# A change to a kernel

A Trainium2 kernel in raw Bass. Each change is traced through the code before it is run; then its result is given, and at the end why.

## The inputs

From the reference program:

~~~python
kernel_name = 'mk_seq_postln_d1_jaxref_r4_b829c3'
~~~

The reference program's inputs, by name, type and shape:

~~~text
L0_attn_x: float32 [8, 512, 256]
L0_attn_norm1_w: float32 [256]
L0_attn_norm1_b: float32 [256]
L0_attn_gate_w: float32 [256, 512]
L0_attn_gate_b: float32 [512]
L0_attn_state_w: float32 [256, 256]
L0_attn_state_b: float32 [256]
L0_attn_out_w: float32 [256, 256]
L0_attn_out_b: float32 [256]
L0_attn_norm2_w: float32 [256]
L0_attn_norm2_b: float32 [256]
L0_attn_mlp_w1: float32 [256, 1024]
L0_attn_mlp_b1: float32 [1024]
L0_attn_mlp_w2: float32 [1024, 256]
L0_attn_mlp_b2: float32 [256]
L0_ffn_ln_gamma: float32 [256]
L0_ffn_ln_beta: float32 [256]
L0_ffn_abel_w: float32 [256, 256]
L0_ffn_abel_b: float32 [256]
L0_ffn_moe_gate_w: float32 [256, 8]
L0_ffn_moe_gate_b: float32 [8]
L0_ffn_ew1: float32 [8, 256, 512]
L0_ffn_eb1: float32 [8, 512]
L0_ffn_ew2: float32 [8, 512, 256]
L0_ffn_eb2: float32 [8, 256]
L0_ffn_gens: float32 [3, 256, 256]
L0_ffn_gc_w: float32 [512, 1]
L0_ffn_gc_b: float32 [1]
~~~

## The kernel

This version passes the check below. Parts that the changes do not touch are left out, as marked.

~~~python
import concourse.bass as bass
from concourse import mybir
from contextlib import ExitStack
F32 = mybir.dt.float32
BF16 = mybir.dt.bfloat16
I32 = mybir.dt.int32
U32 = mybir.dt.uint32
ALU = mybir.AluOpType
ACT = mybir.ActivationFunctionType
AX = mybir.AxisListType
P = 128
BATCHES, TOKENS, D = 8, 512, 256
KC = D // P
TT = TOKENS // P
HID = 1024
HC = HID // P
# ... lines 17 to 52 left out
def phase_a(nc, t, kept, scratch, added):
# ... lines 54 to 59 left out
    with ctx:
# ... lines 61 to 83 left out
        mlp_b1 = sb("mlp_b1", [P, HC])
# ... lines 85 to 93 left out
        mlp_w2 = sb("mlp_w2", [P, 2, HC, D], BF16)
# ... lines 95 to 106 left out
        weights = [(gate_w, "gate_w", KC, 2 * D), (state_w, "state_w", KC, D), (out_w, "out_w", KC, D),
                   (mlp_w1, "mlp_w1", KC, HID), (mlp_w2, "mlp_w2", HC, D)]
# ... lines 109 to 131 left out
        xn2_s = sb("xn2_s", [P, 2, KC, TOKENS], BF16)
# ... lines 133 to 135 left out
        h_s = shared[:, 0:4096].bitcast(BF16).rearrange("p (s k n) -> p s k n", s=2, k=HC)
# ... lines 137 to 201 left out
        z2T_done, xn2_r, xn2_head, xn2_tail = [sem(n) for n in ("z2T_done", "xn2_r", "xn2_head", "xn2_tail")]
# ... lines 203 to 411 left out
        def _(act):
# ... lines 413 to 498 left out
            def gelus(j, ks):
                for k in ks:
                    act.wait_ge(m_done, HC * j + k + 1)
                    wait(act, h_tail, HC * j + k + 1 - HR)
                    nc.scalar.activation(hf[:, k % HR], bank[5 + (2 + k) % 3][:, :], ACT.Gelu,
                                         bias=mlp_b1[:, k:k + 1]).then_inc(hf_r, 1)
                    act.wait_ge(hf_r, HC * j + k + 1)
# ... lines 506 to 523 left out
            for i in range(BATCHES):
# ... lines 525 to 532 left out
                if i > 0:
# ... lines 534 to 536 left out
                    gelus(i - 1, range(2, HC - 1))
                    if i >= LAG:
                        branch_gelus(i - LAG)
                    gelus(i - 1, (HC - 1,))
# ... lines 541 to 557 left out
            gelus(LAST, range(2, HC))
# ... lines 559 to 569 left out
        def _(dve):
# ... lines 571 to 762 left out
            def norm2_split(j):
                dve.wait_ge(xn2_r, 2 * j + 2)
                wait(dve, m_done, HC * j)
                split(xn2_s, xn2[:, :, :], xn2_head, xn2_tail, j)
# ... lines 767 to 782 left out
            def gelu_tail(j, k):
                dve.wait_ge(h_head, HC * j + k + 1)
# ... lines 785 to 850 left out
                after_mark()
                wait(dve, sent[j % 2], 16 * 2 * TT * (j // 2))
                nc.vector.tensor_copy(rows[:, j % 2, :, FIRST:FIRST + 1].bitcast(I32),
                                      topi[:, :, 0:1]).then_inc(first_r, 1)
                nc.vector.tensor_tensor(td[:, j * TT:(j + 1) * TT], top[:, :, 1], top[:, :, 0], ALU.subtract)\
                    .then_inc(gap_r, 1)
                mark(nc.vector.tensor_copy(topf[:, :, :].rearrange("p r n -> p n r"), topi[:, :, 0:2]))
            def one_hots(j):
                after_mark()
                mark(*[nc.vector.tensor_tensor(
                    oh[:, r, j % 2 * TT:j % 2 * TT + TT],
                    iota8[:, :].rearrange("p (a e) -> p a e", a=1).to_broadcast([P, TT, NE]),
                    topf[:, r].rearrange("p (n a) -> p n a", a=1).to_broadcast([P, TT, NE]), ALU.is_equal)
                    for r in range(2)])
            def picks(j):
                after_mark()
                wait(dve, rank_done, j)
                nc.vector.tensor_tensor(picked[:, :, :], oh[:, 0, j % 2 * TT:j % 2 * TT + TT], oh[:, 1, j % 2 * TT:j % 2 * TT + TT],
                                        ALU.add).then_inc(picked_r, 1)
            def count_on(j):
                dve.wait_ge(picked_r, j + 1)
                mark(nc.vector.reduce_sum(picked_sum[:, :], picked[:, :, :].rearrange("p n e -> p e n"), AX.X))
                after_mark()
                wait(dve, rank_done, j)
                nc.vector.tensor_tensor(seen[:, (j + 1) % 2], seen[:, j % 2], picked_sum[:, :], ALU.add)\
                    .then_inc(seen_r, 1)
            def places(j):
                dve.wait_ge(rank_done, j + 1)
                link(nc.vector.tensor_tensor(
                    prod[:, :, :, :].rearrange("p r n e -> p r (n e)"),
                    bank[3 if j == LAST else 4][:, 0:TT * NE].rearrange("p (a m) -> p a m", a=1).to_broadcast([P, 2, TT * NE]),
                    oh[:, :, j % 2 * TT:j % 2 * TT + TT].rearrange("p r n e -> p r (n e)"), ALU.mult))
                link(nc.vector.reduce_sum(posf[:, :, :].rearrange("p r n -> p (r n)"),
                                          prod[:, :, :, :].rearrange("p r n e -> p (r n) e"), AX.X))
                nc.vector.tensor_copy(pos[:, :, j * TT:(j + 1) * TT], posf[:, :, :]).then_inc(pos_r, 1)
            def dots(j, ns=range(TT)):
                wait(dve, part_r, TT * j)
                for n in ns:
                    dve.wait_ge(gelu_r, TT * j + n + 1)
                    nc.vector.scalar_tensor_tensor(scrap[:, n], abel[j % 2][:, n, 0:D], -1.0, gc1_row[:, :], ALU.mult,
                                                   ALU.mult, accum_out=abel[j % 2][:, n, D:DG]).then_inc(part_r, 1)
            def weigh(j):
                at = slice(j * TT, (j + 1) * TT)
                def tag(c):
                    return rows[:, j % 2, :, c]
                dve.wait_ge(gap_exp, j + 1)
                link(nc.vector.tensor_scalar(wv[:, :], td[:, at], 1.0, None, ALU.add))
                link(nc.vector.reciprocal(wv[:, :], wv[:, :]))
                wait(dve, sent[j % 2], 16 * 2 * TT * (j // 2))
                nc.vector.tensor_tensor(tag(SECOND_W), td[:, at], wv[:, :], ALU.mult).then_inc(weight_r, 1)
                dve.wait_ge(weight_r, 2 * j + 1)
                nc.vector.tensor_tensor(tag(MORE_W), wv[:, :], tag(SECOND_W), ALU.subtract).then_inc(weight_r, 1)
            def sums(j, ns=range(TT)):
                wait(dve, abx_stored, 16 * j)
                for n in ns:
                    nc.vector.scalar_tensor_tensor(abx[:, n], v[:, n], rs3[:, 0, n:n + 1], abel[j % 2][:, n, 0:D],
                                                   ALU.mult, ALU.add).then_inc(abx_r, 1)
            def routed(j, gj):
                for k in range(3):
                    gelu_tail(gj, k)
                if gj + 2 < BATCHES:
                    norm1_stats(gj + 2, gj % 2)
                gelu_tail(gj, 3)
                if j >= 0:
                    z4_tails(j)
                for k in range(4, HC - 2):
                    gelu_tail(gj, k)
                if gj + 2 < BATCHES:
                    norm1_rows(gj + 2, gj % 2)
                gelu_tail(gj, HC - 2)
                if j >= 0:
                    logit_rows(j)
                    tops(j)
                    top_indices(j)
                    top_floats(j)
                    one_hots(j)
                    picks(j)
                gelu_tail(gj, HC - 1)
                if j >= 0:
                    dots(j)
# ... lines 931 to 940 stand in the diff
                    routed(j, i - 1)
                else:
                    pair_sum()
                    norm1(1, 1)
                deltas(i)
                if i == 0:
                    token_weights()
                    weight_tails((3,))
                scans(i, j)
                if i == 0:
                    turn_matrix()
                if i < LAST:
                    norm1_split(i + 1)
                if i == 0:
                    weight_tails((4,))
                if i == 1:
                    turned_biases()
                if i == LAST:
                    w1_tails((0,))
                norm2(i)
                if i > 0:
                    branch_sum(i - 1, 1 - i % 2, 0)
                if j >= 0:
                    weigh(j)
                    places(j)
                    count_on(j)
                norm2_rows(i)
                if i == 0:
                    gate_column()
                if i > 0:
                    branch_sum(i - 1, 1 - i % 2, 1)
                    norm3(i - 1)
            def picked_of(j):
                tops(j)
                top_indices(j)
                top_floats(j)
                one_hots(j)
                picks(j)
            def dot_and_sum(n):
                dots(LAST, (n,))
                sums(LAST, (n,))
            norm2_split(LAST)
            norm3_rows(LAST - 1)
            w1_tails((1, 2))
            gelu_tail(LAST, 0)
            gelu_tail(LAST, 1)
            w1_tails((3,))
            gelu_tail(LAST, 2)
            gelu_tail(LAST, 3)
            z4_tails(LAST - 1)
            w1_tails((4,))
            gelu_tail(LAST, 4)
            gelu_tail(LAST, 5)
            w1_tails((5,))
            gelu_tail(LAST, 6)
            gelu_tail(LAST, 7)
            logit_rows(LAST - 1)
            picked_of(LAST - 1)
            dots(LAST - 1)
            sums(LAST - 1)
            weigh(LAST - 1)
            places(LAST - 1)
            count_on(LAST - 1)
            w1_tails((6,))
            branch_sum(LAST, LAST % 2, 0)
            w1_tails((7,))
            branch_sum(LAST, LAST % 2, 1)
            norm3(LAST)
            w2_tails((0,))
            norm3_rows(LAST)
            w2_tails((1,))
            z4_tails(LAST)
            w2_tails((2,))
            logit_rows(LAST, dot_and_sum)
            picked_of(LAST)
            count_on(LAST)
            weigh(LAST)
            places(LAST)
            w2_tails((3, 4))
            def each_tile(x):
# ... lines 1021 to 1055 left out
        def _(pe):
# ... lines 1057 to 1093 left out
            def turn2(j):
                pe.wait_ge(z2_r, TT * j + TT)
                wait(pe, hf_r, HC * j)
# ... lines 1097 to 1100 left out
            def turn4(j, i):
                pe.wait_ge(z4_r, TT * j + TT)
                if i < BATCHES:
                    pe.wait_ge(g_r, 4 * i + 4)
                elif i == BATCHES:
                    pe.wait_ge(x1_r, 2 * LAST + 2)
                else:
                    pe.wait_ge(v_r, 2 * BATCHES)
                turn(rows[:, j % 2], turn_banks(j), z4T_done)
            def mlp_up(j, ms):
                def up_bank(m):
                    return bank[5 + (2 + m) % 3][:, :]
                def weight(m):
                    return lambda s, k: mlp_w1[:, s, k, m * P:(m + 1) * P]
                def rows_of_step(s, k):
                    return xn2_s[:, s, k]
                if 0 in ms:
                    pe.wait_ge(xn2_head, j + 1)
                    wait(pe, v_r, 2 * j)
                    for m in range(2):
                        part_product(nc, up_bank(m), weight(m), rows_of_step, KC, ((0, 0), (1, 0)), True, False)
                    pe.wait_ge(xn2_tail, j + 1)
                    for m in range(2):
                        part_product(nc, up_bank(m), weight(m), rows_of_step, KC, ((0, 1),), False, True)\
                            .then_inc(m_done, 1)
                for m in ms:
                    if m < 2:
                        continue
                    if m >= 3:
                        pe.wait_ge(hf_r, HC * j + m - 2)
                    split_product(nc, up_bank(m), weight(m), rows_of_step, KC).then_inc(m_done, 1)
# ... lines 1132 to 1143 left out
            def mlp_down(j, halves):
                pe.wait_ge(h_tail, HC * j + HC)
                for h in halves:
                    for n in (2 * h, 2 * h + 1):
                        last = split_product(nc, token_pair(6 + h)[:, n % 2], lambda s, k: h_s[:, s, k, n * P:(n + 1) * P],
                                             lambda s, k: mlp_w2[:, s, k], HC)
# ... lines 1150 to 1229 left out
            def fold(e):
                pe.wait_ge(raw_in[(NE + e) % RAW], 16 * ((NE + e) // RAW) + 16)
                w2t = raw[(NE + e) % RAW]
                for c in range(FC):
                    m = FC * e + c
                    if m < 2:
                        pe.wait_ge(gelu_r, TT * (LAST - 1) + m + 1)
                        pe.wait_ge(lg_r, 2 * TT * LAST)
                    elif m == 2:
                        pe.wait_ge(hf_r, HC * BATCHES)
                    elif m == 3:
                        pe.wait_ge(pos_r, LAST)
                    if m < 4 * FC:
                        wait(pe, w2_tail, m - 3)
                    elif m >= 4 * FC + 2:
                        pe.wait_ge(w2_tail, m - 5)
                    for k in range(KC):
                        last = nc.tensor.matmul(fold_bank(m)[:, 0:DG], w2t[:, k * FE + c * P:k * FE + (c + 1) * P],
                                                turnmat[:, k], start=k == 0, stop=k == KC - 1)
                    last.then_inc(fold_done, 1)
            def turn_mat(src, b, done):
                for m in range(KC):
                    for k in range(KC):
                        last = nc.tensor.transpose(mat(b)[:, k, m * P:(m + 1) * P], src[:, m, k * P:(k + 1) * P],
                                                   ident[:, :])
                last.then_inc(done, 1)
            def product(lhsT, rhs, b, done):
                for m in range(KC):
                    for k in range(KC):
                        last = nc.tensor.matmul(mat(b)[:, m], lhsT[:, k, m * P:(m + 1) * P], rhs[:, k],
                                                start=k == 0, stop=k == KC - 1)
                last.then_inc(done, 1)
            def exponential_round(n, lhs, rhs, paired=False):
                for s in range(GENS):
                    if isinstance(n, int) and n == 0:
                        pe.wait_ge(gens_in, 16)
                    else:
                        pe.wait_ge(mat_r, n - GENS + s + 1)
                    turn_mat(lhs[:, s], s, turned)
                for s in range(GENS):
                    pe.wait_ge(aT_r, n + s + 1)
                    if paired:
                        pe.wait_ge(rhs_r, n - GENS + s + 1)
                    product(aT[:, s], rhs[:, s], GENS + s, prod_done)
            def first_pair():
                turn_mat(X[:, 0], 6, pair_turned)
            def first_product():
                pe.wait_ge(pair_r, 1)
                product(aT[:, 0], X[:, 1], 7, pair_done)
            def second_pair():
                pe.wait_ge(turnmat_r, 1)
                turn_mat(L[:, 0], 6, pair_turned)
            def second_product():
                pe.wait_ge(pair_r, 2)
                product(aT[:, 1], X[:, 2], 7, pair_done)
            exponential_round(0, A, A)
            exponential_round(GENS, A2, U, True)
            exponential_round(2 * GENS, L, U, True)
            turn1(0)
            pe.wait_ge(sq_r, 6)
            squarings = pe.value_load(sq_i[0:1, 0:1], min_val=1, max_val=SQ_MAX)
            with pe.Fori(0, squarings) as k:
                exponential_round(k * GENS + 3 * GENS, X, X)
            pe.wait_ge(mat_r, squarings * GENS + 3 * GENS)
            for i in range(BATCHES):
                j = i - LAG
                if i == 0:
                    pe.wait_ge(w_tail, 1)
                first_gates(i)
                if i == 1:
                    pe.wait_ge(turnmat_r, 2)
                if i > 0:
                    turn2(i - 1)
                gates(i, range(KC, 2 * KC))
                if i == 0:
                    pe.wait_ge(mean_done, 6)
                step_size(i)
                if i == 1:
                    pe.wait_ge(w_tail, len(weights))
                if i == 0:
                    first_pair()
                    token_bias()
                    first_product()
# ... lines 1313 to 1320 stand in the diff
                if i == 1:
                    turned_biases()
                states(i)
                if i > 0:
                    mlp_down(i - 1, (0,))
                if j >= 0:
                    ranks(j)
                if i == 0:
                    second_pair()
                if i < LAST:
                    turn1(i + 1)
                if i == 0:
                    second_product()
                    pe.wait_ge(w_tail, 3)
                project(i)
                if i > 0:
                    mlp_down(i - 1, (1,))
            turn2(LAST)
            mlp_up(LAST, range(0, 2))
            turn4(LAST - 1, BATCHES)
            mlp_up(LAST, range(2, HC))
            branch(LAST - 1, BATCHES)
            mlp_down(LAST, (0,))
            ranks(LAST - 1)
            mlp_down(LAST, (1,))
            fold(0)
            fold(1)
            turn4(LAST, BATCHES + 1)
            fold(2)
            branch(LAST, BATCHES + 1)
            fold(3)
            ranks(LAST)
            pe.wait_ge(seen_r, BATCHES)
            nc.tensor.matmul(bank[2][:, 0:NE], ones[:, :], seen[:, BATCHES % 2, :], start=True, stop=True)\
                .then_inc(cnt_done, 1)
            for e in range(4, NE):
                fold(e)
    numbers = sorted(s.num for s in used)
    nc.gpsimd.sem_clear(range(numbers[0], numbers[-1] + 1))
    nc.all_engine_barrier()
def moe(nc, t, scratch, added, out):
    keep = ExitStack()
    with keep:
        def ksb(name, shape, dt=F32):
            return keep.enter_context(nc.sbuf_tensor(name, shape, dt))
        ident = ksb("ident_b", [P, P])
        gamma, beta = ksb("gamma", [P, KC]), ksb("beta", [P, KC])
        tef = ksb("tef", [P, QT])
        tile_expert, tile_row = ksb("tile_expert", [P, QT], I32), ksb("tile_row", [P, QT], I32)
        nowhere = ksb("nowhere", [P, QT, ST])
        turnmat = ksb("turnmat", [P, KC, DG])
        words = ksb("words", [P, BATCHES * 2 * TT * DG])
        rows_of_experts = words[:, :].rearrange("p (b r t d) -> p b r t d", b=BATCHES, r=2, t=TT)
        W1 = NE * KC * FE
        w1_s = words[:, 0:W1].bitcast(BF16).rearrange("p (s n) -> p s n", s=2)
        w2_s = words[:, W1:W1 + NE * FC * DG].bitcast(BF16).rearrange("p (s n) -> p s n", s=2)
        ebias = ksb("ebias", [P, NE * DG])
        eb1 = ksb("eb1", [P, NE * FC])
        gc_b = ksb("gc_b", [P, 1])
        neg_half = ksb("neg_half", [P, 2 * TT])
        eps_t = ksb("eps_t", [P, TT])
        phase_a(nc, t, locals(), scratch, added)
        abx = ksb("abx_all", [P, BATCHES, TT, D])
        abel = ksb("abel_all", [P, BATCHES, TT, DG])
        experts(nc, locals(), scratch, out)
def experts(nc, kept, scratch, out):
    ident, w1_s, w2_s, eb1, ebias, abx, abel, tef, tile_expert, tile_row, nowhere = [kept[n] for n in (
        "ident", "w1_s", "w2_s", "eb1", "ebias", "abx", "abel", "tef", "tile_expert", "tile_row", "nowhere")]
    gamma, beta = kept["gamma"], kept["beta"]
    got, gc_b, neg_half, eps_t = [kept[n] for n in ("rows_of_experts", "gc_b", "neg_half", "eps_t")]
    MIX = 3
    zs_dram, ys_dram, ab_dram, abx_dram = [scratch[n] for n in ("zs", "ys", "abel", "abx")]
    ctx = ExitStack()
    with ctx:
        def sb(name, shape, dt=F32):
            return ctx.enter_context(nc.sbuf_tensor(name, shape, dt))
        def pb(name, shape, dt=F32):
            return ctx.enter_context(nc.psum_tensor(name, shape, dt))
        def sem(name):
            return ctx.enter_context(nc.semaphore(name))
# ... lines 1401 to 1746 left out
~~~

## The check

Each version is built for the chip and then run in the instruction-level simulator with its race detector on. The run must end, and the outputs must be finite and agree with the reference within bounds. A version can fail by a data race, a semaphore race, a deadlock, NaN or inf, wrong values, a read of memory that it has not written, or a refusal by the build. The simulator fills memory that was never written with NaN and refuses most reads of bytes that still belong to an earlier tile.

## Change 1, to the kernel above

~~~diff
--- before.py
+++ after.py
@@ -931,10 +931,10 @@
             for i in range(BATCHES):
                 j = i - LAG
                 gate_product(i)
+                if i > 0:
+                    norm2_split(i - 1)
                 if j >= 0:
                     norm3_rows(j)
-                if i > 0:
-                    norm2_split(i - 1)
                 gate_split(i)
                 gate_tails(i)
                 if i > 0:
@@ -1313,8 +1313,9 @@
                     pe.wait_ge(w_tail, 2)
                 else:
                     if j >= 0:
-                        turn4(j, i)
-                    mlp_up(i - 1, range(0, HC - 1))
+                        mlp_up(i - 1, range(0, 2))
+                    turn4(j, i)
+                    mlp_up(i - 1, range(2, HC - 1))
                     if j >= 0:
                         branch(j, i)
                     mlp_up(i - 1, (HC - 1,))
~~~

### Trace

1. The hunks, in diff order.
 - Vector loop: `norm2_split(i - 1)` moves ahead of `norm3_rows(j)`. It touches `xn2`, `xn2_s`, `xn2_head`, `xn2_tail`, and waits on `xn2_r` and `m_done`.
 - Tensor loop: `mlp_up(i - 1, range(0, 2))` now stands under `if j >= 0:`. `turn4(j, i)` stands outside that test, followed by `mlp_up(i - 1, range(2, HC - 1))`. These touch `m_done`, `z4T_done`, `rows[:, j % 2]`, `turn_banks(j)`, and up-banks 5, 6 and 7.

2. What is `LAG`? Its line is left out. The epilogue calls `turn4(LAST - 1, BATCHES)` and `turn4(LAST, BATCHES + 1)`. The loop ends at i = 7 with j = 7 - LAG, so batches 6 and 7 are left to the epilogue, which gives LAG = 2. `routed(j, i - 1)` with its inner `if j >= 0` agrees that j can be negative when i > 0. Hence j = -1 at i = 1.

3. Vector hunk, i = 3, j = 1. `norm2_split(2)` waits `xn2_r` at 6 and `m_done` at 16. `xn2_r` belongs to rows of batch 2, begun by `norm2_rows(2)` in the previous trip. With all eight increments from each batch, the sixteenth `m_done` is the end of `mlp_up(1)`, issued by PE at i = 2. Neither wait names a result of `norm3_rows(1)`. The body of `norm3_rows` is left out. On the printed waits this hoist adds no cycle, and it matches the PE order, where the up product now precedes `turn4`.

4. Tensor hunk at a middle trip, i = 3, j = 1. Steps 0 and 1 of `mlp_up(2)` go into `bank[5 + 2 % 3]` = 7 and `bank[5 + 3 % 3]` = 5, and add two to `m_done`. `turn4(1, 3)` follows, then steps 2 to 6, then `branch`, then step 7. All eight increments are present. Does `turn_banks` overlap 5 or 7? That helper is left out. The epilogue already places `turn4(LAST - 1, BATCHES)` between `mlp_up(LAST, range(0, 2))` and the rest, which shows the intended order for one parity only.

5. First trip with i > 0: i = 1, j = -1. The `if j >= 0` fails, so `mlp_up(0, range(0, 2))` is never issued, here or later. No other call supplies these steps for batch 0. Two `m_done` increments are lost, and so are the PE waits `xn2_head >= 1` and `xn2_tail >= 1`.

6. The same trip now issues `turn4(-1, 1)`. Its waits are `z4_r >= 4 * -1 + 4 = 0`, which holds at once, and `g_r >= 8`. It then transposes `rows[:, 1]`, because -1 % 2 = 1, before any batch's rows exist in that slot. Slot 1 is first due for batch 1's z4 at a later trip. It also posts `z4T_done` for a batch that does not exist. Whether some left-out setup line fills `rows`, or aliases it with written storage, cannot be seen. So whether this reads unwritten bytes is not settled by printed lines.

7. Count `m_done` for batch 0. Step 2 has no `hf_r` wait and gives 1. `gelus` for k = 0 accepts that 1 and reads bank 7, although step 2 wrote bank 6. This is a wrong operand, and `hf_r` becomes 1. Step 3 waits `hf_r >= 1` and gives 2. The pattern continues: step 6 waits 4 and gives 5; step 7 waits `hf_r >= 5`, met by k = 4, and gives 6. Then k = 5 takes `m_done >= 6`.

8. Does k = 6 ever start? It needs `m_done >= 7`, and only 6 exist. PE next issues `mlp_down(0, (0,))`, which begins with `pe.wait_ge(h_tail, HC)`, that is 8. `h_tail` for k = 6 and 7 follows `gelu_tail`, which waits `h_head >= k + 1`, fed from the gelus. ScalarE is in-order and stands at k = 6; VectorE stands at `gelu_tail(0, 6)`. The next `m_done` increments would come from `mlp_up(1)` at i = 2, behind the blocked `mlp_down` on the PE queue. The cycle is closed: PE on `h_tail`, VectorE on `h_head`, ScalarE on `m_done`.

9. Weighing. The hang is certain on every schedule that gets so far: 6 increments against a wait for 7. The stray transpose comes earlier in time, and reads unwritten bytes if `rows` is really blank. The misread of bank 7 would give wrong values only if the run ended. Resting on the printed counts, the forecast is a deadlock in the second trip, with the unwritten read as the nearest rival.

Verdict before the run: it deadlocks (chance of passing: 2 in 100).

### Result

The version failed with a data race.

~~~text
RaceCondition: Single-core race (core 0)
READ(xn2_s) without proper synchronization with prior op WRITE(xn2_s) which is DVE instruction #139, but this READ is only synchronized with DVE instructions through #133.
Prior Instruction I-1902 : DVE TensorCopy wait:S[xn2_r]>=2 out=[dt.bfloat16@xn2_s_set:[[2048, 128], [1, 1024]]] in=[dt.float32@shared_set+8192:[[9216, 128], [1, 1024]]]  update:S[xn2_head]++1
Current Instruction I-3947 :  PE Matmult out=[dt.float32@bank6_set:[[512, 128], [1, 512]]] in=[dt.bfloat16@xn2_s_set:[[2048, 128], [1, 512]], dt.bfloat16@mlp_w1_set+256:[[4096, 128], [1, 128]]] start_tensor_calc=True stop_tensor_calc=False tile_size=(128, 128) tile_position=(0, 0) 
~~~

## Trying a fix

Step 5 found it: at `i == 1` the skipped `mlp_up(0, range(0, 2))` drops the waits on `xn2_head` and `xn2_tail`. I-3947, a PE matmul into bank 6, is step 2 of the up product; it reads what DVE #139, I-1902, writes. The repair exchanges the two calls' guards.

~~~diff
--- before.py
+++ after.py
@@ -1313,7 +1313,7 @@
                     pe.wait_ge(w_tail, 2)
                 else:
+                    mlp_up(i - 1, range(0, 2))
                     if j >= 0:
-                        mlp_up(i - 1, range(0, 2))
-                    turn4(j, i)
+                        turn4(j, i)
                     mlp_up(i - 1, range(2, HC - 1))
                     if j >= 0:
~~~

Batch 0 gets its two `xn2_s` waits and all eight `m_done` increments again, and `turn4(-1, 1)` is gone. From `i == 2` the first two up steps still precede `turn4`, the order of the epilogue. The risk is in left-out lines: a ScalarE queue that needs `z4T_done` before it supplies `xn2_r` would deadlock, and `turn_banks` could meet bank 5 or 7. Both seem unlikely, so a pass is expected. Chance of passing: 82 in 100.

The patched version passed the check.

The run confirms that exchanging the guards cures the race; the patched version was not run on a chip. It also shows that the deadlock risk and the bank risk, which the forecast guessed from left-out lines, do not fail this check. The intended order stays from `i == 2` on, where both calls run. Nothing of the change's reordering is given up. Neither the VectorE hoist nor the conditional `turn4` was tested alone.

## Why change 1 failed

The Trainium skill's overview gives the rule: engines run in parallel, and only a semaphore orders a write on one before a read on another. Before the change `mlp_up(i - 1, range(0, HC - 1))` ran on every trip with `i > 0`. Its `if 0 in ms:` branch holds the waits on `xn2_head`, which I-1902 posts, and on `xn2_tail`, and queue order on PE carried them to the later steps.

A chip has the same unordered pair and could read stale `xn2_s`. The products of steps 0 and 1 for batch 0, due in banks 7 and 5, would also be missing there (not run).

The trace in hindsight. Step 5 stopped early. It recorded the lost waits but did not ask which remaining instruction relied on them. Steps 7 and 8 then followed the missing `m_done` counts and the misread bank. Step 7 even noted that step 2 has no `hf_r` wait. Set beside the waits lost in step 5 and `return xn2_s[:, s, k]`, that points to an unordered read, met before the hang of step 8.

The count of 6 against a wait for 7 recounts correctly, but that hang lies later and was not reached. Step 9 ranked it first and named an unwritten read, not the race, as the nearest rival. Step 8 also says that PE next issues `mlp_down`; `turned_biases()` and `states(1)` come between.

Step 6's stray `turn4(-1, 1)` is real in the failing code, but the message reports nothing about it. The patched version drops that call and restores the lost steps. It keeps the VectorE hoist that step 3 cleared.

To carry over. When a call moves under a condition that is false on some trip, list the waits inside it, and check every later instruction on that engine that relied on them for a read or a write. Count the lost increments as well.
